# A change to a kernel

A Trainium2 kernel in raw Bass. Each change is traced through the code before it is run; then its result is given, and at the end why.

## The inputs

From the reference program:

~~~python
kernel_name = 'mk_seq_preln_d2_jaxref_r8_71c4a5'
~~~

The reference program's inputs, by name, type and shape:

~~~text
L0_attn_hidden_states: float32 [4, 512, 256]
L0_attn_W_in: float32 [4384, 256]
L0_attn_conv_w: float32 [2304, 4]
L0_attn_conv_b: float32 [2304]
L0_attn_dt_bias: float32 [32]
L0_attn_A_log: float32 [32]
L0_attn_D_param: float32 [32]
L0_attn_norm_w: float32 [2048]
L0_attn_W_out: float32 [256, 2048]
L0_ffn_w1: float32 [704, 256]
L0_ffn_w2: float32 [704, 256]
L0_ffn_w3: float32 [256, 704]
L1_attn_W_qkv: float32 [256, 768]
L1_attn_W_o: float32 [256, 256]
L1_ffn_gate_w: float32 [64, 256]
L1_ffn_e_bias: float32 [64]
L1_ffn_w1: float32 [64, 128, 256]
L1_ffn_w2: float32 [64, 256, 128]
L1_ffn_shared_up_w: float32 [512, 256]
L1_ffn_shared_down_w: float32 [256, 512]
~~~

## The kernel

This version passes the check below. Parts that the changes do not touch are left out, as marked.

~~~python
from contextlib import ExitStack
import numpy as np
import concourse.bass as bass
from concourse import mybir
ALU = mybir.AluOpType
ACT = mybir.ActivationFunctionType
AX = mybir.AxisListType
F32 = mybir.dt.float32
F16 = mybir.dt.float16
BF16 = mybir.dt.bfloat16
U32 = mybir.dt.uint32
P = 128
B, L, D = 4, 512, 256
T = L // P
KD = D // P
NTOK = B * L
# ... lines 17 to 25 left out
GK = GF // P
UNITS = T * G
FF = 704
FT = (FF + P - 1) // P
AH, AD = 16, 16
MROWS, BROWS = 3, 12
QPARTS, KPARTS = (0, 0, 1, 1, 0, 2), (0, 1, 0, 1, 2, 0)
# ... lines 33 to 39 stand in the diff
EG = E // NG
SCALE = 2.5
SH = 512
ST = SH // P
XW = D + E + 1
PAIRS = E // 2
# ... lines 46 to 48 left out
BLOCK_T = NTOK // P // BLOCKS
# ... lines 50 to 54 left out
class Signal:
    def __init__(self, sem, step, per_row, start):
        self.sem, self.step, self.per_row, self.start = sem, step, per_row, start
        self.total = 0
    def inc(self, instruction):
        self.total += 1
        instruction.then_inc(self.sem, self.step)
    def free_at_first(self, engine):
        for _ in range(self.start):
            self.inc(engine.drain())
    def upto(self, k, b=0):
        value = (self.start + k + b * self.per_row) * self.step
        assert value > 0
        return value
    def last(self):
        return self.total * self.step
class Router:
    def __init__(self, rt, eoh, ids, xnT):
# ... lines 73 to 82 left out
        self.s8, self.masked, self.sel, self.nos = tiles(1160, 32), tiles(1280, 256), tiles(1536, 256), tiles(1792, 32)
# ... lines 84 to 86 left out
def build(nc, a, per_row):
    with ExitStack() as ctx:
        signals = {}
        def sb(name, shape, dt=F32):
            return ctx.enter_context(nc.sbuf_tensor(name, shape, dt))
        def signal(name, step=1, start=0):
            s = Signal(ctx.enter_context(nc.semaphore(name)), step, per_row.get(name, 0), start)
            signals[name] = s
            return s
        pb = [ctx.enter_context(nc.psum_tensor(f"bank{i}", [P, 512], F32)) for i in range(8)]
        xslot = nc.dram_tensor("xslot", (1 + E * CAP + T * TOPK * P, XW), F32).ap()
        acc = nc.dram_tensor("acc", (SUMS * (NTOK + CAP), D), F32).ap()
# ... lines 99 to 102 left out
        wout = sb("wout", [P, INTER // P, D])
# ... lines 104 to 115 left out
        before = small["before"]
        slot0 = small["slot0"]
        noslot = small["noslot"]
        sum0 = small["sum0"]
        tokid, eps = small["tokid"], small["eps"]
        ffnw = sb("ffnw", [P, 3 * FT * P])
        w1q, w2q = (ffnw[:, i * FT * P:(i + 1) * FT * P].bitcast(F16).rearrange("p (k n) -> p k n", k=KD) for i in range(2))
# ... lines 123 to 129 stand in the diff
        xn = sb("xn", [P, T, D])
        xnT = sb("xnT", [P, KD, L])
        stats = sb("stats", [P, T, 6])
        mv = sb("mv", [P, T, 2])
# ... lines 134 to 142 left out
        def carve(buf, at, n, dt=F32):
# ... lines 144 to 177 left out
        pob = sb("pob", [P, T, D])
# ... lines 179 to 184 left out
        qks = carve(pool_a, 0, AH * L, BF16).rearrange("p (h s n) -> p h s n", s=2, h=AH)
        qs, ks = qks[:, :, 0], qks[:, :, 1]
        parts = [carve(pool_b, i * 1536, 1536, BF16).rearrange("p (s n) -> p s n", s=6) for i in range(2)]
        rest = [carve(pool_b, 3072 + i * L, L) for i in range(2)]
        vt = carve(pool_b, 4096, T * AH * AV).rearrange("p (t h n) -> p t h n", t=T, h=AH)
        pT = [carve(pool_c, at, 512) for at in (0, 512, 1024, 3840, 4352, 4864, 5376, 6144)]
        oT = [carve(pool_c, 3584 + i * P, P) for i in range(2)]
        yat = carve(pool_c, 1536, T * D).rearrange("p (t n) -> p t n", t=T)
        yT = carve(pool_c, 2560, KD * L).rearrange("p (k n) -> p k n", k=KD)
        wq = carve(pool_c, 6144, KD * D).rearrange("p (k n) -> p k n", k=KD)
        wk = carve(pool_c, 6656, KD * D).rearrange("p (k n) -> p k n", k=KD)
        wv = carve(pool_c, 7168, KD * D).rearrange("p (k n) -> p k n", k=KD)
        wo = carve(pool_c, 7680, KD * D).rearrange("p (k n) -> p k n", k=KD)
        nmax = sb("nmax", [P, T * AH])
        mrest = sb("mrest", [P, AQ])
        mparts = [sb(f"mparts{i}", [P, AQ, MROWS], BF16) for i in range(2)]
        rsums = sb("rsums", [P, AQ])
        wsel = xrow[:, :, D:D + E]
# ... lines 203 to 208 left out
        sd = carve(pool_b, 7168, ST * D).rearrange("p (k n) -> p k n", k=ST)
        slots = sb("slots", [P, T, 8], U32)
        WB = 8
        W1, W2 = 2 * KD * P, 2 * D
# ... lines 213 to 222 left out
        load_group = [g for g, n in enumerate(loads_of) for _ in range(n)]
# ... lines 224 to 230 left out
        ys = [carve(pool_b, 3616 + i * D, D) for i in range(WB)]
        target = [sb(f"target{i}", [P, 1], U32) for i in range(WB)]
        in_pool_c = pool_c.shape[1] // (BLOCK_T * D)
        part_sum = [[carve(pool_c, n * BLOCK_T * D, BLOCK_T * D) if n < in_pool_c
                     else joint[:, (n - in_pool_c) * BLOCK_T * D:(n - in_pool_c + 1) * BLOCK_T * D]
# ... lines 236 to 252 left out
        ln_stats, ln_rstd, ln_xn, ln_T, ln_done = (signal(n) for n in ("ln_stats", "ln_rstd", "ln_xn", "ln_T", "ln_done"))
# ... lines 254 to 263 left out
        yd_mm, yo_mm, ds_mm, yd_read, yo_read, S_ready = (signal(n) for n in ("yd_mm", "yo_mm", "ds_mm", "yd_read", "yo_read", "S_ready"))
        y_sum = signal("y_sum")
        g_ready, g_sq, ssq_mm, ssq_read, out_mm, po_read = (signal(n) for n in ("g_ready", "g_sq", "ssq_mm", "ssq_read", "out_mm", "po_read"))
        ms_mm, ms_ready, rms_rstd = signal("ms_mm"), signal("ms_ready"), signal("rms_rstd")
# ... lines 268 to 276 stand in the diff
            signal(n) for n in ("sel_ready", "w_ready", "pos_mm", "slots_ready", "out_ready", "cum_ready"))
        scattered, cleared = signal("scattered", 16), signal("cleared", 16)
        wm_loaded = [signal(f"wm_loaded{i}", 16) for i in range(len(loads_of))]
        xd_loaded = [signal(f"xd_loaded{i}", 16) for i in range(WB)]
# ... lines 281 to 291 left out
        attention_steps = []
        VALUES_BEHIND = 2
        of_group = [[n for n, u in enumerate(AUNITS) if u[0] == g] for g in range(len(AGROUPS))]
        for g in range(len(AGROUPS) + 2):
            ahead = of_group[g] if g < len(AGROUPS) else []
            behind = of_group[g - 2] if g >= 2 else []
            turns = max(len(ahead), len(behind))
# ... lines 299 to 305 stand in the diff
        for g in range(len(AGROUPS)):
            last = of_group[g][-1] + VALUES_BEHIND
            i = attention_steps.index(("exp", last)) + 1 if last < len(AUNITS) else len(attention_steps)
# ... lines 309 to 315 stand in the diff
        attention_steps.insert(attention_steps.index(("turn", 13)) + 1, ("normalize", 0))
        for i, n in ((9, 2), (5, 1), (0, 0)):
            attention_steps.insert(i, ("next", n))
        last_steps = [step for step in attention_steps if step != ("normalize", 0)]
        last_steps.insert(last_steps.index(("project", 0)) + 1, ("normalize", 0))
        last_steps.insert(last_steps.index(("turn", 13)) + 1, ("apply", 0))
        last_steps.insert(last_steps.index(("turn", 14)), ("turn norm", 0))
        of_pair_done = [max(g for g, (t, _) in enumerate(AGROUPS) if t // 2 == p) + 1 for p in range(2)]
        FIRST, LAST = -G, UNITS
        def ahead_of(s):
            g, r = s // T + 1, s % T
            if g >= G:
                return [], [], [], []
            x, z, turn = ([(kind, g, j) for j in range(GK)] for kind in "xzT")
            return [([], [x[0]], [x[1]], []), ([turn[0]], [x[2]], [z[0]], [turn[1]]),
                    ([turn[2]], [x[3]], [z[1]], []), ([turn[3]], [z[2]], [z[3]], [])][r]
# ... lines 332 to 340 left out
        def bank_of(tile):
            n = ring.index(tile)
# ... lines 343 to 362 left out
        def pair_count(b, n, p):
            return 2 * place(b, n) + p + 1
# ... lines 365 to 386 left out
        def load_sums(eng, g, copies):
            for q in copies:
                r0 = q * (NTOK + CAP) + g * BLOCK_T * P
                sums_loaded[g].inc(eng.dma_start(part_sum[g][q], acc[r0:r0 + BLOCK_T * P, :].rearrange("(p t) d -> p (t d)", t=BLOCK_T)))
        row_loads = [(wq, a["wq"]), (wk, a["wk"]), (wv, a["wv"]), (wo, a["wo"]), (pool_a[0:BROWS, :], a["rows"]),
                     (su, a["su"]), (sd, a["sd"])]
        wf = [carve(pool_a, i * 1536, 1536) for i in range(3)]
        masks = carve(pool_a, 4608, 2 * P)
# ... lines 395 to 399 left out
        def _(sp):
# ... lines 401 to 417 left out
            def load_tokens(n):
                for h in range(2):
                    r0 = 1 + (h * PAIRS + n) * CAP
                    xd_loaded[n % WB].inc(sp.dma_start(xd[n % WB][h * CAP:(h + 1) * CAP, :], xslot[r0:r0 + CAP, :]))
# ... lines 422 to 432 left out
            def load_dA(b, u):
# ... lines 434 to 436 left out
                elif b > 0 and u == 0:
                    sp.wait_ge(sT_mm.sem, sT_mm.upto(len(AUNITS), b - 1))
                elif b > 0:
# ... lines 440 to 442 left out
                for half in range(2):
                    h = g * GH + half * 4
                    dA_loaded[u % 2].inc(sp.dma_start(dA[u % 2][half], dA_rows[c:c + 1, h:h + 4, :].rearrange("o h k -> o (h k)").to_broadcast([P, 4 * P])))
            def load_dec(b, u):
# ... lines 447 to 449 left out
                elif b > 0:
                    sp.wait_ge(sd_mm.sem, sd_mm.upto(1, b - 1))
                for e in range(2):
                    dec_loaded[n % 2].inc(sp.dma_start(dbuf[n % 2][e * HP:(e + 1) * HP, :],
                                                       dec_rows[c:c + 1, e, g * GK:(g + 1) * GK, :].rearrange("o h k -> o (h k)").to_broadcast([HP, GK * P])))
# ... lines 455 to 457 left out
            def clear(i, n):
                for dst, width, rows_ in ((xslot[1:1 + E * CAP, :], XW, E * CAP), (acc[NTOK:, :], D, SUMS * (NTOK + CAP) - NTOK)):
                    lo, hi = (rows_ // P * k // n * P for k in (i, i + 1))
                    cleared.inc(sp.dma_start(dst[lo:hi, :].rearrange("(k p) w -> p k w", p=P),
                                             xrow[:, 0:1, 0:width].to_broadcast([P, (hi - lo) // P, width])))
            load_x(0)
            sp.wait_ge(pro_dve.sem, 2)
            for b in range(B):
                store_rows(b)
                for u in range(UNITS):
# ... lines 468 to 472 left out
                    elif u == T:
# ... lines 474 to 479 left out
                for dst, src in row_loads:
                    late_loaded.inc(sp.dma_start(dst, src))
                if b + 1 < B:
                    sp.wait_ge(ln_T.sem, ln_T.upto(pair_count(b, 1, 1)))
# ... lines 484 to 493 stand in the diff
            sp.wait_ge(v_mm.sem, v_mm.upto(T, b))
            load_weights(1)
            sp.wait_ge(pv_mm.sem, pv_mm.upto(len(AGROUPS), b))
            sp.wait_ge(wo_mm.sem, wo_mm.upto(2, b))
# ... lines 498 to 518 left out
        def _(act):
# ... lines 520 to 523 left out
            def at(s, k):
                act.wait_ge(s.sem, s.upto(k, b))
# ... lines 526 to 528 left out
            def warm(func):
                warmed.append(func)
                sa.activation(warm_out[0:1, len(warmed) - 1:len(warmed)], eps[0:1, 0:1], func)
            warmed = []
            def norm_copy(n, p_):
                dst = {1: h_hi, 3: routers[b].xnT}.get(n, xnT)
                act.wait_ge(ln_T.sem, ln_T.upto(pair_count(b, n, p_)))
                ln_done.inc(sa.activation(dst[:, :, p_ * 2 * P:(p_ + 1) * 2 * P], turned_bank(b, n, p_)[:, :].rearrange("p (k n) -> p k n", k=KD), ACT.Copy))
            def step_logs():
                at(dt_abs, 1)
                dt_log.inc(sa.activation(l_dt[:, :, :], u_dt[:, :, :], ACT.Exp, scale=-1.0))
                at(dt_log, 1)
                dt_log.inc(sa.activation(l_dt[:, :, :], l_dt[:, :, :], ACT.Ln, bias=1.0))
            def step_decays():
                at(a_ready, 1)
                dec_ready.inc(sa.activation(X[:, :, 0, :], a_[:, :, :], ACT.Exp))
                at(dec_mm, 1)
                dec_ready.inc(sa.activation(X[:, :, 1, :], pb[5][:, 2 * P:2 * P + T * H].rearrange("p (t h) -> p t h", t=T), ACT.Exp))
                dec_ready.inc(sa.activation(dec[:, :], pb[5][:, 2 * P + T * H:2 * P + 2 * T * H], ACT.Exp))
# ... lines 548 to 560 left out
            def silu(tile):
                _, g, j = tile
# ... lines 563 to 568 left out
            def skip_term(tile):
                _, g, j = tile
# ... lines 571 to 576 left out
            def gate(tile):
                _, g, j = tile
# ... lines 579 to 582 left out
            def turned(tile):
                _, g, j = tile
# ... lines 585 to 588 left out
                elif g == 1 and b > 0:
# ... lines 590 to 604 left out
            def read_squares(p_):
                at(ssq_mm, T * (G - 1) + 2 * p_ + 2)
                cols = slice(p_ * 2 * P, (p_ + 1) * 2 * P)
# ... lines 608 to 627 left out
            def ffn():
                warm(ACT.Sigmoid)
# ... lines 630 to 638 left out
            def qkv():
                for p_ in range(2):
                    norm_copy(2, p_)
                for m in range(5):
                    if m < 4:
                        at(qk_mm, m + 1)
                        part1.inc(sa.activation(parts[m // 2][:, m % 2 * 3, :], pb[2 + m][:, :], ACT.Copy, scale=1.0 if m % 2 else AD ** -0.5))
                    if m >= 1:
                        at(qk_rest, m)
                        part2.inc(sa.activation(parts[(m - 1) // 2][:, (m - 1) % 2 * 3 + 1, :], rest[(m - 1) % 2], ACT.Copy))
                for q in range(2):
# ... lines 650 to 656 stand in the diff
            def attention(coming):
                here = b
                for step, n in attention_steps if coming is not None else last_steps:
                    if step == "next":
                        if coming is not None and n != 1:
                            row(coming)
                            if n == 0:
                                step_logs()
# ... lines 665 to 671 stand in the diff
                        oT_done.inc(sa.activation(oT[n % 2], pb[4 + n % 2][:, 0:P], ACT.Copy))
                    elif step == "rows":
                        t, q = AGROUPS[n]
                        at(mT_mm, n + 1)
                        mrow_done.inc(sa.activation(qs[0:MROWS, q * AQ:(q + 1) * AQ, t * P:(t + 1) * P],
                                                    pb[7][0:MROWS, :].rearrange("p (h k) -> p h k", h=AQ), ACT.Copy))
                    elif step == "turn outputs":
                        turn_outputs(n)
                    elif step == "turn norm":
                        norm_copy(3, n)
                    elif step == "exp":
                        _, t, _, nh = AUNITS[n]
                        at(sT_mm, n + 1)
                        if n >= len(pT):
                            at(pv_mm, AUNITS[n - len(pT)][0] + 1)
                        exp_done.inc(sa.activation(pT[n % len(pT)][:, 0:nh * (t + 1) * P], pb[(2, 3, 6)[n % 3]][:, 0:nh * (t + 1) * P], ACT.Exp))
# ... lines 688 to 754 left out
            pro_act.inc(sa.activation(expA[:, :], expA[:, :], ACT.Exp))
# ... lines 756 to 765 left out
            for r in range(B):
                coming = r + 1 if r + 1 < B else None
                row(r)
                mixer_steps()
                ffn()
                qkv()
                if coming is not None:
                    row(coming)
# ... lines 774 to 779 stand in the diff
                else:
                    finish()
            def square(i):
                act.wait_ge(hT_mm.sem, hT_mm.upto(i + 1))
                act.wait_ge(y_mm.sem, y_mm.upto(max(i - 1, 0)))
                hq_ready.inc(sa.activation(hq[i % 2], pb[6 + i % 2][:, 0:P], ACT.Square))
            square(0)
            for i in range(PAIRS):
# ... lines 788 to 793 left out
                for h in range(2):
                    rows = slice(h * CAP, (h + 1) * CAP)
                    e = h * PAIRS + i
                    ins = sa.activation(y[rows, :], pb[4 + i % 2][rows, 0:D], ACT.Copy, scale=xd[i % WB][rows, D + e:D + e + 1])
# ... lines 798 to 803 left out
        def _(pe):
            mm = nc.tensor.matmul
            def transpose(out, in_, size=P):
                return nc.tensor.transpose(out, in_, ident[0:size, 0:size])
# ... lines 808 to 810 left out
            def at(s, k):
                pe.wait_ge(s.sem, s.upto(k, b))
# ... lines 813 to 815 left out
            def norm_T(n, p_):
# ... lines 817 to 820 left out
                ln_T.inc(last)
            def normed(n):
                pe.wait_ge(ln_done.sem, ln_done.upto(pair_count(b, n, 1)))
            def step_products():
                for t in range(T):
                    for k in range(KD):
                        last = mm(pb[5][:, t * H:(t + 1) * H], xnT[:, k, t * P:(t + 1) * P], win[:, k, DTC:DTC + H],
                                  start=(k == 0), stop=(k == KD - 1))
                dt_mm.inc(last)
            def step_sums():
                at(a_ready, 1)
                for s, m in enumerate((upto_, ones)):
                    last = mm(pb[5][:, 2 * P + s * T * H:2 * P + (s + 1) * T * H], m[:, :], a_[:, :, :].rearrange("p t h -> p (t h)"),
# ... lines 834 to 841 left out
            def unit_matrices():
                at(rows_ready, 1)
                for i in range(4):
                    last = mm(pb[4][:, i * P:(i + 1) * P], identb[:, :], identb[:, :], start=True, stop=True)
                ident_mm.inc(last)
            def products_bc():
                at(silu_done, 2)
                for c in range(T):
                    last = mm(pb[3][:, c * P:(c + 1) * P], BT[:, c * P:(c + 1) * P], CTm[:, c * P:(c + 1) * P], start=True, stop=True)
# ... lines 851 to 869 left out
            def turn_in(tile):
                _, g, j = tile
# ... lines 872 to 918 left out
            def stay_awake(times, bank):
                for _ in range(times):
                    mm(bank[:, :], identb[:, :], unread, start=True, stop=True)
            def mean_squares(p_):
                at(ssq_read, p_ + 1)
                for i in range(2):
                    t = 2 * p_ + i
                    last = mm(pb[p_][:, i:i + 1], ssqT[:, t * P:(t + 1) * P], selcol[:, :], start=True, stop=True)
# ... lines 927 to 950 left out
            def ffn():
# ... lines 952 to 955 left out
                for f in range(FT + 2):
                    if f < FT:
                        for side, w in enumerate((w1q, w2q)):
                            if f >= 2:
                                at(hid_done, f - 1)
                            for k in range(KD):
                                for part in (h_hi, h_lo):
                                    last = mm(pb[2 + 2 * side + f % 2][:, :], w[:, k, f * P:(f + 1) * P], part[:, k, :],
                                              start=(k == 0 and part is h_hi), stop=(k == KD - 1 and part is h_lo))
                            up_mm.inc(last)
                    if f >= 2:
                        at(hh_done, f - 1)
                        at(hl_done, f - 1)
                        for t in range(T):
                            for part in (hh, hl):
                                last = mm(pb[down_bank[t]][:, 0:D], part[:, f - 2, t * P:(t + 1) * P], w3q[:, f - 2, :],
# ... lines 972 to 974 left out
            def qkv():
                for p_ in range(2):
                    norm_T(2, p_)
                normed(2)
                at(late_loaded, len(row_loads))
                for m in range(4):
                    half, w = m // 2, (wq, wk)[m % 2]
                    for k in range(KD):
                        last = mm(pb[2 + m][:, :], w[:, k, half * P:(half + 1) * P], xnT[:, k, :], start=(k == 0), stop=(k == KD - 1))
                    qk_mm.inc(last)
                for t in range(T):
                    for k in range(KD):
                        last = mm(pb[6 + t // 2][:, (t % 2) * D:(t % 2 + 1) * D], xnT[:, k, t * P:(t + 1) * P], wv[:, k, :],
                                  start=(k == 0), stop=(k == KD - 1))
                    v_mm.inc(last)
# ... lines 990 to 999 stand in the diff
                    out = pb[n % 2][:, i * w:(i + 1) * w]
                    mm(out, qs[0:ROWS, h0 + i, t * P:(t + 1) * P], ks[0:ROWS, h0 + i, 0:w], start=True, stop=False)
                    last = mm(out[:, t * P:w], identb[:, :], maskb[:, :], start=False, stop=True)
                s_mm.inc(last)
            def maxima_rows(g):
                at(mp_done, g + 1)
                if g == 0:
                    at(v_done, 2)
                else:
                    at(mrow_done, g)
                for i in range(AQ):
                    last = mm(pb[7][0:MROWS, i * P:(i + 1) * P], mparts[g % 2][:, i, :], identb[:, :], start=True, stop=True)
                mT_mm.inc(last)
            def transposed_scores(n):
                g, t, h0, nh = AUNITS[n]
                w = (t + 1) * P
                bank = pb[(2, 3, 6)[n % 3]]
                at(mrow_done, g + 1)
                if n >= 3:
                    at(exp_done, n - 2)
                for i in range(nh):
# ... lines 1021 to 1033 stand in the diff
                    pe.wait_ge(dec_ready.sem, dec_ready.upto(3, b + 1))
                for kb in range(t + 1):
                    for h, (n, i) in enumerate(heads):
                        last = mm(pb[4 + g % 2][h * AV:(h + 1) * AV, 0:P], vt[:, kb, q * AQ + h, :],
                                  pT[n % len(pT)][:, (i * (t + 1) + kb) * P:(i * (t + 1) + kb + 1) * P], start=(kb == 0), stop=(kb == t))
                pv_mm.inc(last)
            def turn_outputs(p_):
                at(o_done, of_pair_done[p_])
                at(mrow_done, len(AGROUPS))
# ... lines 1043 to 1046 left out
            def project_out(p_):
                at(yT_done, p_ + 1)
                for i in range(2):
                    t = 2 * p_ + i
                    for k in range(KD):
                        last = mm(pb[t][:, 0:D], yT[:, k, t * P:(t + 1) * P], wo[:, k, :], start=(k == 0), stop=(k == KD - 1))
                wo_mm.inc(last)
            def turn(g):
                at(oT_done, g + 1)
                o_mm.inc(transpose(pb[4 + g % 2][:, P:2 * P], oT[g % 2]))
            def attention(coming):
# ... lines 1058 to 1060 left out
                for step, n in attention_steps if coming is not None else last_steps:
                    if step == "max":
                        scores(n)
                    elif step == "rows":
                        maxima_rows(n)
                    elif step == "exp":
                        transposed_scores(n)
                    elif step == "values":
                        weighted_values(n)
                    elif step == "turn":
                        turn(n)
                    elif step == "turn outputs":
                        turn_outputs(n)
                    elif step == "project":
                        project_out(n)
                    elif step == "turn norm":
                        norm_T(3, n)
                    elif step == "next" and n == 2 and coming is not None:
# ... lines 1079 to 1081 left out
            def router_logits(p_=None):
                lo, hi = tiles_of(p_)
                pe.wait_ge(ln_done.sem, ln_done.upto(pair_count(b, 3, hi // 2 - 1)))
                for t in range(lo, hi):
                    for k in range(KD):
                        last = mm(logit_bank(b, p_)[:, t * E:(t + 1) * E], routers[b].xnT[:, k, t * P:(t + 1) * P], gw[:, k, :],
                                  start=(k == 0), stop=(k == KD - 1))
                lg_mm.inc(last)
            def shared_up(f):
# ... lines 1091 to 1094 left out
                for k in range(KD):
                    last = mm(up_bank(b, f)[:, :], su[:, k, f * P:(f + 1) * P], routers[b].xnT[:, k, :], start=(k == 0), stop=(k == KD - 1))
                su_mm.inc(last)
            def shared_down(p_):
                if p_ == 0:
                    at(hs_ready, ST)
                for t in range(2 * p_, 2 * p_ + 2):
                    for f in range(ST):
                        last = mm(sum_bank(b, p_)[:, (t % 2) * D:(t % 2 + 1) * D], hs[:, f, t * P:(t + 1) * P], sd[:, f, :],
# ... lines 1104 to 1106 left out
            def positions(coming, p_=None):
                lo, hi = tiles_of(p_)
                at(cum_ready, nth_half(p_))
                for i in range(lo, hi):
                    out = position_bank(b, p_)[:, i * E:(i + 1) * E]
                    mm(out, before[:, :], routers[b].sel[:, i, :], start=True, stop=False)
                    last = mm(out, ones[:, :], cum[:, i, :], start=False, stop=True)
# ... lines 1114 to 1170 left out
            pro_pe.inc(mm(pb[7][:, 0:3], ones[:, :], absum, start=True, stop=True))
# ... lines 1172 to 1177 left out
            for r in range(B):
                coming = r + 1 if r + 1 < B else None
                row(r)
                mixer_steps()
# ... lines 1182 to 1187 stand in the diff
                    normed(0)
                    step_products()
                    row(r)
                attention(coming)
# ... lines 1192 to 1201 left out
            def hidden(i):
# ... lines 1203 to 1205 left out
                for k in range(KD):
                    for e in range(2):
                        last = mm(pb[2 + i % 2][e * CAP:(e + 1) * CAP, 0:P], xdT[i % 2][:, k, e * CAP:(e + 1) * CAP], w1m[i][:, e, k, :],
# ... lines 1209 to 1220 left out
            for i in range(PAIRS):
# ... lines 1222 to 1229 left out
                for e in range(2):
                    last = mm(pb[4 + i % 2][e * CAP:(e + 1) * CAP, 0:D], hq[i % 2][:, e * CAP:(e + 1) * CAP], w2m[i][:, e, :],
# ... lines 1232 to 1234 left out
        def _(dve):
# ... lines 1236 to 1239 left out
            def at(s, k):
                dve.wait_ge(s.sem, s.upto(k, b))
# ... lines 1242 to 1338 left out
            def mixer_steps():
                for s in range(LAST):
                    _, early, late, _ = ahead_of(s)
# ... lines 1342 to 1361 left out
            def ffn():
                for p_ in range(2):
                    dve.wait_ge(ln_done.sem, ln_done.upto(pair_count(b, 1, p_)))
                    cols = slice(p_ * 2 * P, (p_ + 1) * 2 * P)
                    h_lo_done.inc(v.tensor_tensor(h_lo[:, :, cols], pb[p_][:, :].rearrange("p (k n) -> p k n", k=KD), h_hi[:, :, cols], ALU.subtract))
                for f in range(FT):
# ... lines 1368 to 1372 left out
                    hid_done.inc(v.tensor_tensor(hid[f % 2], pb[4 + f % 2][:, :], sg[f % 2], ALU.mult))
                    at(hh_done, f + 1)
                    hl_done.inc(v.tensor_tensor(hl[:, f, :], hid[f % 2], hh[:, f, :], ALU.subtract))
            def add_ffn(t):
                at(down_mm, t + 1)
                link(v.tensor_tensor(xb[:, t, :], pb[down_bank[t]][:, 0:D], xb[:, t, :], ALU.add))
            def qkv():
                at(late_loaded, len(row_loads))
                for m in range(5):
                    if m < 4:
                        at(part1, m + 1)
                        if m >= 2:
                            at(part3, m - 1)
                        qk_rest.inc(v.scalar_tensor_tensor(out=rest[m % 2], in0=pb[2 + m][:, :], scalar=1.0 if m % 2 else AD ** -0.5,
                                                           in1=parts[m // 2][:, m % 2 * 3, :], op0=ALU.mult, op1=ALU.subtract))
                    if m >= 1:
                        at(part2, m)
                        i = (m - 1) % 2 * 3
                        part3.inc(v.tensor_tensor(parts[(m - 1) // 2][:, i + 2, :], rest[(m - 1) % 2], parts[(m - 1) // 2][:, i + 1, :],
                                                  ALU.subtract))
            def values_norm(g):
                t, q = AGROUPS[g]
                at(o_mm, g + 1)
                sums = pb[4 + g % 2][:, P:2 * P].rearrange("p (h w) -> p h w", h=AQ)
                if g >= 1:
                    at(o_done, g)
                link(v.reciprocal(rsums[:, :], sums[:, :, AD]))
                o_done.inc(v.tensor_tensor(yat[:, t, q * AQ * AD:(q + 1) * AQ * AD].rearrange("p (h w) -> p h w", h=AQ),
                                           sums[:, :, 0:AD], heads(rsums[:, :], AQ, AD), ALU.mult))
            def add_attention(p_):
                if p_ == 0:
                    if b == 0:
                        wait_cleared(dve)
                    else:
                        dve.wait_ge(scattered.sem, scattered.upto(T * TOPK, b - 1))
                at(wo_mm, p_ + 1)
# ... lines 1409 to 1417 stand in the diff
                        at(s_mm, n + 1)
                        src = pb[n % 2][:, 0:nh * w].rearrange("p (h k) -> p h k", h=nh)
                        max_done.inc(v.tensor_reduce(nmax[:, t * AH + h0:t * AH + h0 + nh], src, AX.X, ALU.max, negate=True))
                    elif step == "turn":
                        values_norm(n)
                    elif step == "normalize":
                        add_attention(0)
                    elif step == "apply":
                        norm_apply(3, 0)
                        norm_apply(3, 1)
                    elif step == "next" and n < 2 and coming is not None:
# ... lines 1429 to 1434 left out
            def group_maxima(p_=None):
# ... lines 1436 to 1438 left out
                link(v.tensor_tensor(r.sbi[:, lo:hi, :], r.sc[:, lo:hi, :], ebias[:, :].unsqueeze(1).to_broadcast([P, hi - lo, E]), ALU.add))
# ... lines 1440 to 1444 left out
            def best_groups(p_=None):
# ... lines 1446 to 1457 left out
                link(v.tensor_tensor(r.goh[:, lo:hi, :, :], iota8[:, :].unsqueeze(1).unsqueeze(3).to_broadcast([P, hi - lo, NG, TKG]),
                                     r.gif[:, lo:hi, 0:TKG].unsqueeze(2).to_broadcast([P, hi - lo, NG, TKG]), ALU.is_equal))
                gmask = r.gmask[:, lo:hi, :]
                link(v.tensor_reduce(gmask, r.goh[:, lo:hi, :, :], AX.X, ALU.add))
                link(v.tensor_scalar(gmask, gmask, BIG, -BIG, ALU.mult, ALU.add))
                link(v.tensor_tensor(r.masked[:, lo:hi, :].rearrange("p t (g e) -> p (t g) e", e=EG),
                                     r.sbi[:, lo:hi, :].rearrange("p t (g e) -> p (t g) e", e=EG),
                                     gmask.rearrange("p t g -> p (t g)").unsqueeze(2).to_broadcast([P, (hi - lo) * NG, EG]), ALU.add))
            def best_experts(p_=None):
# ... lines 1467 to 1470 left out
                for t in range(lo, hi):
                    last = v.max(r.em8[:, t, :], r.masked[:, t, :])
                link(last)
                settle(dve)
                for t in range(lo, hi):
                    last = v.max_index(r.ei[:, t, :], r.em8[:, t, :], r.masked[:, t, :])
                link(last)
                link(v.tensor_copy(r.eif[:, lo:hi, :], r.ei[:, lo:hi, :]))
                link(v.tensor_tensor(eoh, iota64[:, :].unsqueeze(1).unsqueeze(3).to_broadcast([P, hi - lo, E, TOPK]),
                                     r.eif[:, lo:hi, 0:TOPK].unsqueeze(2).to_broadcast([P, hi - lo, E, TOPK]), ALU.is_equal))
# ... lines 1481 to 1500 left out
            def expert_slots(p_=None):
# ... lines 1502 to 1507 left out
                link(v.tensor_tensor(sid, ppos, slot0[:, :].unsqueeze(1).to_broadcast([P, hi - lo, E]), ALU.add))
                link(v.tensor_tensor(sid, sid, kept, ALU.mult))
# ... lines 1510 to 1514 left out
                link(v.scalar_tensor_tensor(out=nos, in0=s8, scalar=0.0, in1=noslot[:, lo * 8:hi * 8], op0=ALU.is_equal, op1=ALU.mult))
# ... lines 1516 to 1573 left out
            v.tensor_copy(identb[:, :], ident[:, :])
            v.tensor_copy(xrow[:, 0, XW - 1:XW], small["empty"])
            for i in range(SETS):
                v.tensor_scalar(sum_at[:, i:i + 1], sum0[:, 0:1], float(2 * i * (NTOK + CAP)), None, ALU.add)
            for e in range(2):
                v.tensor_copy(dcol[e * HP:(e + 1) * HP, :], dpar[e * HP:(e + 1) * HP, e:H:2])
            last = v.tensor_reduce(selcol[:, :], ident[:, 0:P:32], AX.X, ALU.add)
# ... lines 1581 to 1587 stand in the diff
            pro_dve.inc(v.tensor_scalar(nthr, thr, -0.5, None, ALU.mult))
            dve.wait_ge(pro_dve.sem, 4)
            pro_dve.inc(v.tensor_scalar(thr, thr, 0.5, None, ALU.mult))
            dve.wait_ge(pro_dve.sem, 5)
# ... lines 1592 to 1600 left out
            between(None, 0)
            for r in range(B):
                coming = r + 1 if r + 1 < B else None
                row(r)
# ... lines 1605 to 1616 stand in the diff
                else:
                    finish()
            def take_tokens(i):
                dve.wait_ge(xdT_mm.sem, xdT_mm.upto(i + 1))
# ... lines 1621 to 1652 left out
        def _(pool):
            p = nc.gpsimd
            b = 0
            def at(s, k):
                pool.wait_ge(s.sem, s.upto(k, b))
# ... lines 1658 to 1664 left out
            def norm_rstd(n, tiles=range(T)):
                for t in tiles:
                    pool.wait_ge(ln_stats.sem, ln_stats.upto(tile_count(b, n, t)))
                    settle(pool)
                    link(p.tensor_scalar(vare[:, t:t + 1], mv[:, t, 1:2], 1.0, EPS, ALU.mult, ALU.add))
# ... lines 1670 to 1681 left out
            def chunk_products(u, half):
                c, hs_ = u % T, slice(half * 4, half * 4 + 4)
                at(L_ready, 2 * u + half + 1)
                M_ready.inc(p.tensor_tensor(M[u % 2][:, hs_, :], Lx[:, hs_, :],
                                            cbm[:, c * P:(c + 1) * P].unsqueeze(1).to_broadcast([P, 4, P]), ALU.mult))
# ... lines 1687 to 1752 left out
            pro_pool.inc(p.tensor_tensor(wout[:, :, :], wout[:, :, :], normw[:, :].unsqueeze(2).to_broadcast([P, INTER // P, D]), ALU.mult))
            for r in range(B):
# ... lines 1755 to 1759 left out
                v_ones.inc(p.memset(vt[:, :, :, AD:AV], 1.0))
# ... lines 1761 to 1764 left out
                for g in range(len(AGROUPS)):
# ... lines 1766 to 1788 left out
def constants():
    r = np.arange(P)
    upto = (r[:, None] <= r[None, :]).astype(np.float32)
    q, k = np.arange(L, dtype=np.float32), np.arange(L, dtype=np.float32)
    slopes = (2.0 ** (-8.0 / np.arange(1, AH + 1, dtype=np.float32))).astype(np.float32)
    def parts(v):
        out = []
        for _ in range(3):
            bits = np.ascontiguousarray(v).view(np.uint32)
            out.append(((bits + 0x7FFF + (bits >> 16 & 1)) & 0xFFFF0000).astype(np.uint32).view(np.float32))
            v = v - out[-1]
        return out
    qrows, krows = np.zeros((BROWS, AH, L), np.float32), np.ones((BROWS, AH, L), np.float32)
    for i, (at_q, slope) in enumerate(zip(parts(-slopes[:, None] * q[None, :]), parts(slopes))):
# ... lines 1803 to 1806 left out
    rows = (np.stack([qrows, krows], 2).reshape(BROWS, -1).view(np.uint32) >> 16).astype(np.uint16)
    mask = np.where(r[None, :] > r[:, None], -BIG, 0.0).astype(np.float32)
    rep = lambda v: np.ascontiguousarray(np.broadcast_to(np.asarray(v, np.float32), (P, len(v))))
    c = dict(ident=np.eye(P, dtype=np.float32), upto=upto, after=np.ascontiguousarray(1 - upto),
             before=(upto - np.eye(P, dtype=np.float32)), ones=np.ones((P, P), np.float32),
             rows=rows.view(np.float32),
             iota8=rep(np.arange(NG)), iota64=rep(np.arange(E)), slot0=rep(1 + CAP * np.arange(E)),
             eps=np.full((P, 1), EPS, np.float32),
             tokid=np.arange(NTOK, dtype=np.float32).reshape(-1, P).T.copy(),
             noslot=(1 + E * CAP + (r[:, None, None] + P * (TOPK * np.arange(T)[None, :, None] + np.arange(8)[None, None, :]))
                        ).reshape(P, -1).astype(np.float32),
             empty=(NTOK + r[:, None] % CAP).astype(np.float32),
             sum0=((r[:, None] // CAP + 2 * np.arange(2)[None, :]) * (NTOK + CAP)).astype(np.float32))
    return dict(rows=c["rows"], masks=np.concatenate([mask, mask.T], 1), consts=np.concatenate([c[n] for n in CONSTS], 1))
def layouts(i):
# ... lines 1822 to 1828 stand in the diff
        return out
    def rep(v):
        return np.ascontiguousarray(np.broadcast_to(v, (P, len(v))))
    flat = lambda w: np.ascontiguousarray(w.reshape(P, -1))
    wqkv = i["L1_attn_W_qkv"]
    out = dict(
        x=np.ascontiguousarray(i["L0_attn_hidden_states"]), win=tiles(i["L0_attn_W_in"].T),
        convw=np.ascontiguousarray(i["L0_attn_conv_w"].reshape(CT, P, TAPS).transpose(1, 0, 2)),
        convb=np.ascontiguousarray(i["L0_attn_conv_b"].reshape(CT, P).T),
        dtb=rep(i["L0_attn_dt_bias"]), alog=rep(i["L0_attn_A_log"]), dpar=rep(i["L0_attn_D_param"]),
        normw=np.ascontiguousarray(i["L0_attn_norm_w"].reshape(-1, P).T), wout=tiles(i["L0_attn_W_out"].T),
        w1=flat(tiles(padded(i["L0_ffn_w1"].T, D, FT * P))), w2=flat(tiles(padded(i["L0_ffn_w2"].T, D, FT * P))),
        w3=flat(tiles(padded(i["L0_ffn_w3"].T, FT * P, D))),
        wq=tiles(by_place(wqkv[:, 0:D])), wk=tiles(by_place(wqkv[:, D:2 * D])), wv=tiles(wqkv[:, 2 * D:]), wo=tiles(i["L1_attn_W_o"]),
        gw=tiles(i["L1_ffn_gate_w"].T), ebias=rep(i["L1_ffn_e_bias"]),
        su=tiles(i["L1_ffn_shared_up_w"].T), sd=tiles(i["L1_ffn_shared_down_w"].T),
        w1m=np.ascontiguousarray(i["L1_ffn_w1"].reshape(E, P, KD, P).transpose(0, 3, 2, 1)),
        w2m=np.ascontiguousarray(i["L1_ffn_w2"].transpose(0, 2, 1)))
    out["params"] = np.concatenate([out.pop(n).reshape(P, -1) for n in PARAMS], 1)
    return out
def kernel(**inputs):
    from concourse import bacc
    from concourse.bass_utils import run_bass_kernel_spmd
    arrays = {**layouts({k: np.asarray(v) for k, v in inputs.items()}), **constants()}
    def program(per_trip):
        nc = bacc.Bacc("TRN2", target_bir_lowering=False, num_devices=1)
        aps = {n: nc.dram_tensor(f"in_{n}", x.shape, F32, kind="ExternalInput").ap() for n, x in arrays.items()}
        aps["out"] = nc.dram_tensor("out", (B, L, D), F32, kind="ExternalOutput").ap()
        return nc, build(nc, aps, per_trip)
    _, counts = program({})
# ... lines 1859 to 1862 left out
~~~

## The check

Each version is built for the chip and then run in the instruction-level simulator with its race detector on. The run must end, and the outputs must be finite and agree with the reference within bounds. A version can fail by a data race, a semaphore race, a deadlock, NaN or inf, wrong values, a read of memory that it has not written, or a refusal by the build. The simulator fills memory that was never written with NaN and refuses most reads of bytes that still belong to an earlier tile.

## Change 1, to the kernel above

~~~diff
--- before.py
+++ after.py
@@ -33,7 +33,7 @@
 ROWS = BROWS + len(QPARTS) * AD
 AV = 2 * AD
 AQ = 4
-AGROUPS = [(t, q) for half in range(2) for t in range(T) for q in range(half * 2, half * 2 + 2)]
+AGROUPS = [(t, q) for q in range(2) for t in range(T)] + [(t, q) for t in range(T) for q in (2, 3)]
 AUNITS = [(g, t, q * AQ + h, T // (t + 1) or 1) for g, (t, q) in enumerate(AGROUPS)
           for h in range(0, AQ, T // (t + 1) or 1)]
 E, TOPK, NG, TKG, CAP = 64, 6, 8, 4, 64
@@ -123,7 +123,7 @@
         w3q = ffnw[:, 2 * FT * P:3 * FT * P].bitcast(F16).rearrange("p (f n) -> p f n", f=FT)
         identb = sb("identb", [P, P], BF16)
         maskb = sb("maskb", [P, P], BF16)
-        maskTb = sb("maskTb", [P, P], BF16)
+        allowed = sb("allowed", [P, P])
         cum = sb("cum", [P, T + 1, E])
         xrow = sb("xrow", [P, T, XW])
         xb = sb("xb", [P, T, D])
@@ -268,9 +268,9 @@
         up_mm, sig_done, hid_done, hh_done, hl_done, down_mm = (signal(n) for n in ("up_mm", "sig_done", "hid_done", "hh_done", "hl_done", "down_mm"))
         qk_mm, part1, part2, part3, qk_rest, v_mm, v_done, v_ones = (
             signal(n) for n in ("qk_mm", "part1", "part2", "part3", "qk_rest", "v_mm", "v_done", "v_ones"))
-        stacked = [signal(f"stacked{i}", 16) for i in range(2)]
-        s_mm, max_done, mp_done, mT_mm, mrow_done, sT_mm, exp_done, pv_mm, oT_done, o_mm, o_done = (
-            signal(n) for n in ("s_mm", "max_done", "mp_done", "mT_mm", "mrow_done", "sT_mm", "exp_done", "pv_mm", "oT_done", "o_mm", "o_done"))
+        stacked = [signal(f"stacked{i}", 16) for i in range(AQ)]
+        s_mm, max_done, mp_done, mT_mm, mrow_done, sT_mm, exp_done, masked, pv_mm, oT_done, o_mm, o_done = (
+            signal(n) for n in ("s_mm", "max_done", "mp_done", "mT_mm", "mrow_done", "sT_mm", "exp_done", "masked", "pv_mm", "oT_done", "o_mm", "o_done"))
         yT_mm, yT_done, wo_mm = (signal(n) for n in ("yT_mm", "yT_done", "wo_mm"))
         lg_mm, sc_ready, su_mm, sr_ready, hs_ready, sd_mm = (signal(n) for n in ("lg_mm", "sc_ready", "su_mm", "sr_ready", "hs_ready", "sd_mm"))
         sel_ready, w_ready, pos_mm, slots_ready, out_ready, cum_ready = (
@@ -299,7 +299,7 @@
             for i in range(turns):
                 if i < len(ahead):
                     attention_steps.append(("max", ahead[i]))
-                if i == min(1, turns - 1) and 1 <= g <= len(AGROUPS):
+                if i == turns // 2 and 1 <= g <= len(AGROUPS):
                     attention_steps.append(("rows", g - 1))
                 if i < len(behind):
                     attention_steps.append(("exp", behind[i]))
@@ -309,7 +309,8 @@
             attention_steps.insert(i, ("values", g))
         for g in range(len(AGROUPS)):
             i = attention_steps.index(("values", g))
-            attention_steps.insert(min(i + 5, len(attention_steps)), ("turn", g))
+            attention_steps.insert(i + 1, ("copy", g))
+            attention_steps.insert(min(i + 6, len(attention_steps)), ("turn", g))
         i = attention_steps.index(("rows", len(AGROUPS) - 1))
         attention_steps.insert(i + 5, ("turn outputs", 0))
         attention_steps.insert(i + 8, ("project", 0))
@@ -484,10 +485,11 @@
                     xnext_loaded.inc(sp.dma_start(pob[:, :, :], rows_of(a["x"], b + 1)))
                 for half in range(2):
                     sp.wait_ge(part3.sem, part3.upto(2 * half + 2, b))
-                    for i, (qp, kp) in enumerate(zip(QPARTS, KPARTS)):
-                        r0, kp = BROWS + i * AD, kp + 3
-                        stacked[half].inc(sp.dma_start(qks[r0:r0 + AD, half * 8:half * 8 + 8],
-                                                       parts[half][:, qp:kp + 1:kp - qp, :]))
+                    for q in (2 * half, 2 * half + 1):
+                        rows_ = slice(q % 2 * (P // 2), (q % 2 + 1) * (P // 2))
+                        for i, (qp, kp) in enumerate(zip(QPARTS, KPARTS)):
+                            r0, kp = BROWS + i * AD, kp + 3
+                            stacked[q].inc(sp.dma_start(qks[r0:r0 + AD, q * AQ:(q + 1) * AQ], parts[half][rows_, qp:kp + 1:kp - qp, :]))
             b = B - 1
             sp.wait_ge(out_mm.sem, out_mm.upto(UNITS, b))
             sp.wait_ge(down_mm.sem, down_mm.upto(T, b))
@@ -650,7 +652,6 @@
                     at(v_mm, 2 * q + 2)
                     v_done.inc(sa.activation(vt[:, 2 * q:2 * q + 2, :, 0:AD],
                                              pb[6 + q][:, :].rearrange("p (t h n) -> p t h n", t=2, h=AH), ACT.Copy))
-                warm(ACT.Exp)
             def turn_outputs(p_):
                 at(yT_mm, p_ + 1)
                 yT_done.inc(sa.activation(yT[:, :, p_ * 2 * P:(p_ + 1) * 2 * P], pb[7][:, :].rearrange("p (k n) -> p k n", k=KD), ACT.Copy))
@@ -665,7 +666,7 @@
                             else:
                                 step_decays()
                             row(here)
-                    elif step == "turn":
+                    elif step == "copy":
                         at(pv_mm, n + 1)
                         if n >= 2:
                             at(o_mm, n - 1)
@@ -774,6 +775,7 @@
                     for p_ in range(2):
                         norm_copy(0, p_)
                     row(r)
+                warm(ACT.Exp)
                 attention(coming)
                 if coming is not None:
                     between(r, coming)
@@ -990,10 +992,8 @@
             def scores(n):
                 g, t, h0, nh = AUNITS[n]
                 w = (t + 1) * P
-                if n == 0:
-                    at(stacked[0], len(QPARTS))
-                if g == 2 * T:
-                    at(stacked[1], len(QPARTS))
+                if AGROUPS[g] in ((0, 0), (0, 1), (0, 2), (0, 3)):
+                    at(stacked[AGROUPS[g][1]], len(QPARTS))
                 if n >= 2:
                     at(max_done, n - 1)
                 for i in range(nh):
@@ -1021,13 +1021,12 @@
                     for kb in range(t + 1):
                         out = bank[:, i * w + kb * P:i * w + (kb + 1) * P]
                         last = mm(out, ks[0:ROWS, h0 + i, kb * P:(kb + 1) * P], qs[0:ROWS, h0 + i, t * P:(t + 1) * P],
-                                  start=True, stop=(kb < t))
-                    last = mm(out, identb[:, :], maskTb[:, :], start=False, stop=True)
+                                  start=True, stop=True)
                 sT_mm.inc(last)
             def weighted_values(g):
                 t, q = AGROUPS[g]
                 heads = [(n, i) for n in of_group[g] for i in range(AUNITS[n][3])]
-                at(exp_done, of_group[g][-1] + 1)
+                at(masked, of_group[g][-1] + 1)
                 if g >= 2:
                     at(o_done, g - 1)
                 if g == 1 and b + 1 < B:
@@ -1182,6 +1181,7 @@
                 ffn()
                 qkv()
                 if coming is not None:
+                    at(qk_rest, 4)
                     row(coming)
                     for p_ in range(2):
                         norm_T(0, p_)
@@ -1409,9 +1409,18 @@
                 for t in range(2 * p_, 2 * p_ + 2):
                     link(v.tensor_tensor(xb[:, t, :], pb[t][:, 0:D], xb[:, t, :], ALU.add))
                     norm_stats(3, t)
+            def mask_weights(n):
+                _, t, _, nh = AUNITS[n]
+                at(exp_done, n + 1)
+                diagonal = pT[n % len(pT)][:, 0:nh * (t + 1) * P].rearrange("p (h k) -> p h k", h=nh)[:, :, t * P:(t + 1) * P]
+                masked.inc(v.tensor_tensor(diagonal, diagonal, allowed[:, :].unsqueeze(1).to_broadcast([P, nh, P]), ALU.min))
             def attention(coming):
                 here = b
                 for step, n in attention_steps if coming is not None else last_steps:
+                    if step == "exp" and n >= 1:
+                        mask_weights(n - 1)
+                        if n == len(AUNITS) - 1:
+                            mask_weights(n)
                     if step == "max":
                         _, t, h0, nh = AUNITS[n]
                         w = (t + 1) * P
@@ -1581,7 +1590,7 @@
             pro_dve.inc(last)
             dve.wait_ge(w_ffn_loaded.sem, 16 * len(ffn_loads))
             v.tensor_copy(maskb[:, :], masks[:, 0:P])
-            v.tensor_copy(maskTb[:, :], masks[:, P:2 * P])
+            v.tensor_scalar(allowed[:, :], masks[:, P:2 * P], 0.0, 3.0e38, ALU.is_ge, ALU.mult)
             dve.wait_ge(pro_pe.sem, 1)
             pro_dve.inc(v.tensor_scalar(thr, pb[7][:, 0:3], 1.0 / (FF * D), 1e-8, ALU.mult, ALU.add))
             dve.wait_ge(pro_dve.sem, 3)
@@ -1605,12 +1614,13 @@
                 mixer_steps()
                 ffn()
                 norm(2, add_ffn)
-                qkv()
                 if coming is not None:
+                    dve.wait_ge(ln_T.sem, ln_T.upto(pair_count(r, 2, 1)))
                     row(coming)
                     dve.wait_ge(xnext_loaded.sem, xnext_loaded.upto(coming + 1))
                     norm(0)
                     row(r)
+                qkv()
                 attention(coming)
                 if coming is not None:
                     between(r, coming)
@@ -1822,7 +1832,7 @@
     def tiles(w):
         return np.ascontiguousarray(w.reshape(-1, P, w.shape[1]).transpose(1, 0, 2))
     def by_place(w):
-        return np.ascontiguousarray(w.reshape(D, 2, AH // 2, AD).transpose(0, 1, 3, 2)).reshape(D, D)
+        return np.ascontiguousarray(w.reshape(D, AQ, AH // AQ, AD).transpose(0, 1, 3, 2)).reshape(D, D)
     def padded(w, rows, cols):
         out = np.zeros((rows, cols), np.float32)
         out[:w.shape[0], :w.shape[1]] = w
~~~

### Trace

1. The hunks, in the diff's order:
- `AGROUPS` is reordered and `AUNITS` follows it.
- bf16 `maskTb` is replaced by fp32 `allowed` (+256 bytes per partition).
- `stacked` grows to four semaphores and `masked` is added.
- `("rows", g - 1)` moves to `turns // 2`.
- A `("copy", g)` step is added, and `turn` moves from +5 to +6.
- SP stacks per quarter.
- ACT's `warm(ACT.Exp)` moves, and its oT copy runs at `copy`.
- `scores` waits on `stacked[q]`.
- `transposed_scores` drops the mask matmul, and `weighted_values` waits on `masked`.
- PE gains `at(qk_rest, 4)`.
- DVE gains `mask_weights`, builds `allowed`, and runs `norm(0)` before `qkv()`.
- `by_place` groups heads by four.

2. Groups and units. Groups 0..7 are (0..3,0),(0..3,1), then (0,2),(0,3),(1,2),(1,3),(2,2),(2,3),(3,2),(3,3). Units per group are 1,2,4,4,1,2,4,4,1,1,2,2,4,4,4,4, so 44 units. Group 13 is units 32-35, group 14 is 36-39 and group 15 is 40-43. The last group with t<2 is 11, so `of_pair_done` is 12 and 16. This is consistent.

3. Does the quarter stacking match the weights? A column is now q\*64 + ad\*4 + j. Quarter q sits on partitions (q%2)\*64..+63 of `parts[q//2]`, and the destination [16, 4, 2, 512] walks ad, j, s, n in the same order. Each semaphore gets six DMAs of 16 per batch, and PE waits for all six at groups 0, 4, 8 and 9, before the quarter's first score. It matches.

4. Masking. `allowed` is 3.0e38 where `mask.T` is 0, else 0. It is written in the prologue on DVE, and `min` with SBUF operands is legal there. `mask_weights(n-1)` waits for `exp_done` n, and values wait for `masked` of the group's last unit. A `pT` slot is rewritten only after `pv_mm`, which follows `masked`. Can exp overflow? The steepest slope is 2^-0.5, and 0.707\*127 = 89.8 exceeds about 88.7, so masked entries may be +inf. `min(inf, 0)` is 0, so outputs stay finite. Whether an intermediate inf is reported is not settled by the code; it remains a risk.

5. Moving `norm(0)` ahead of DVE `qkv()`. `xn` is still read by PE for norm 2, and the new wait on `ln_T` for (r, 2, 1) covers that. Banks 2-5 are read by DVE up to `qk_rest` 4, each after `part1`, and PE waits for this before `norm_T(0)`. Nothing printed makes `norm(0)` depend on DVE `qkv`. The moved `warm` writes one cell as before, once per row. No fault here.

6. Step order, early and middle. Around groups 8 and 9 the list is: max28, exp24, turn7, V8, copy8, max29, exp25, V9, copy9, max30, turn8, rows11, max31, turn9, max32, exp26, max33, exp27, V10. V10 needs `o_done` 9, that is turn 8, which comes earlier. V9 needs turn 7, which lands just before V8. For the first trips: exp2, V0, copy0, max9, rows2, max10, max11, turn0. exp12 needs V2, placed after exp8. These waits are met.

7. The tail. Block 16 has no ahead units and 36-39 behind, so `turns` is 4 and rows15 enters at i=2: exp36, exp37, rows15, exp38, exp39; block 17 adds exp40..exp43. V13 follows exp37 (35+2) and V14 follows exp41. `insert(i + 6)` for turn 13 counts V13, copy13, rows15, exp38, exp39, exp40, turn13. With R the index of rows15, turn13 is at R+4.
`attention_steps.insert(i + 5, ("turn outputs", 0))` puts it at R+5, moving exp41 to R+6 and V14 to R+7. `insert(i + 8, ("project", 0))` gives R+8. So turn13 now precedes project 0.
In the old list, rows15 preceded exp37 and turn used +5: rows15, exp37, V13, exp38, exp39, turn outputs 0, exp40, exp41, project 0, turn13. Project came first.

8. Does the ordinary list survive this? `normalize` is put after turn13, before project 0. DVE waits there for `wo_mm` 1. PE must first pass turn outputs, exp41 (`exp_done` 39) and V14 (`masked` 40). `mask_weights(39)` ran at exp40, before `normalize`, and V14's `o_done` 13 is turn 12, also earlier. ACT reaches turn outputs after exp40 and the yT copy releases project 0. The first three batches pass this point.

9. The last batch. `last_steps` removes `normalize` and reinserts it after `("project", 0)`. Then `last_steps.insert(last_steps.index(("turn", 13)) + 1, ("apply", 0))` puts `apply` after turn13. The DVE order becomes turn13, apply, exp41 (mask 40), project, normalize. `apply` calls `norm_apply(3, 0)` and `norm_apply(3, 1)`, while `norm_stats(3, t)` for tiles 0 and 1 is inside `add_attention(0)`, run by the later `normalize`.
Pool's `norm_rstd` prints `pool.wait_ge(ln_stats.sem, ...)` for each tile, so the rstd of norm 3 cannot arrive before those stats. The body of `norm_apply` is left out; it needs that rstd, and the printed signal `ln_rstd` is its evident source. DVE then waits on Pool, and Pool waits on stats queued behind that wait on the same DVE queue. PE also stops at its later `masked` waits. The Trainium skill (VectorE/ScalarE queue rules) states strict FIFO for DVE, so the later `normalize` cannot overtake.

10. Weighing. The inverted `apply`/`normalize` order in `last_steps` is fixed when the list is built and is met on every schedule in batch 3. The possible inf of step 4 comes earlier in time, but is harmless to the outputs through `min`. Stacking, mask and bank reuse close. The forecast is a hang in the last batch's attention: DVE in `norm_apply(3, 0)`, Pool on `ln_stats`.

Verdict before the run: it deadlocks (chance of passing: 7 in 100).

### Result

The version produced NaN or inf.

~~~text
NonfiniteError: dt.float32@bank2_set:[[512, 128], [1, 512]]_acted has 125 nonfinite elements, 0.19073486328125%
~~~

## Trying a fix

Step 4 found this overflow and left it as a risk: `pb[2]`, here `bank2`, feeds unmasked scores to `ACT.Exp`, and 125 of its 128 × 512 results (0.1907%) are nonfinite. The mask must precede the exponential. Step 9's `apply` before `normalize` is mended too.

~~~diff
--- before.py
+++ after.py
@@ -320,5 +320,5 @@
         last_steps = [step for step in attention_steps if step != ("normalize", 0)]
         last_steps.insert(last_steps.index(("project", 0)) + 1, ("normalize", 0))
-        last_steps.insert(last_steps.index(("turn", 13)) + 1, ("apply", 0))
+        last_steps.insert(last_steps.index(("turn", 14)), ("apply", 0))
         last_steps.insert(last_steps.index(("turn", 14)), ("turn norm", 0))
         of_pair_done = [max(g for g, (t, _) in enumerate(AGROUPS) if t // 2 == p) + 1 for p in range(2)]
@@ -683,5 +683,5 @@
                     elif step == "exp":
                         _, t, _, nh = AUNITS[n]
-                        at(sT_mm, n + 1)
+                        at(masked, n + 1)
                         if n >= len(pT):
                             at(pv_mm, AUNITS[n - len(pT)][0] + 1)
@@ -1027,5 +1027,5 @@
                 t, q = AGROUPS[g]
                 heads = [(n, i) for n in of_group[g] for i in range(AUNITS[n][3])]
-                at(masked, of_group[g][-1] + 1)
+                at(exp_done, of_group[g][-1] + 1)
                 if g >= 2:
                     at(o_done, g - 1)
@@ -1412,14 +1412,12 @@
             def mask_weights(n):
                 _, t, _, nh = AUNITS[n]
-                at(exp_done, n + 1)
-                diagonal = pT[n % len(pT)][:, 0:nh * (t + 1) * P].rearrange("p (h k) -> p h k", h=nh)[:, :, t * P:(t + 1) * P]
-                masked.inc(v.tensor_tensor(diagonal, diagonal, allowed[:, :].unsqueeze(1).to_broadcast([P, nh, P]), ALU.min))
+                at(sT_mm, n + 1)
+                diagonal = pb[(2, 3, 6)[n % 3]][:, 0:nh * (t + 1) * P].rearrange("p (h k) -> p h k", h=nh)[:, :, t * P:(t + 1) * P]
+                masked.inc(v.tensor_tensor(diagonal, diagonal, allowed[:, :].unsqueeze(1).to_broadcast([P, nh, P]), ALU.add))
             def attention(coming):
                 here = b
                 for step, n in attention_steps if coming is not None else last_steps:
-                    if step == "exp" and n >= 1:
-                        mask_weights(n - 1)
-                        if n == len(AUNITS) - 1:
-                            mask_weights(n)
+                    if step == "exp":
+                        mask_weights(n)
                     if step == "max":
                         _, t, h0, nh = AUNITS[n]
@@ -1591,5 +1589,5 @@
             dve.wait_ge(w_ffn_loaded.sem, 16 * len(ffn_loads))
             v.tensor_copy(maskb[:, :], masks[:, 0:P])
-            v.tensor_scalar(allowed[:, :], masks[:, P:2 * P], 0.0, 3.0e38, ALU.is_ge, ALU.mult)
+            v.tensor_copy(allowed[:, :], masks[:, P:2 * P])
             dve.wait_ge(pro_pe.sem, 1)
             pro_dve.inc(v.tensor_scalar(thr, pb[7][:, 0:3], 1.0 / (FF * D), 1e-8, ALU.mult, ALU.add))
~~~

DVE adds 0 or `-BIG` to the diagonal blocks in PSUM, so `ACT.Exp` sees no positive masked score. Each exp step runs PE, DVE, ACT through `sT_mm`, `masked`, `exp_done`; the bank is rewritten only after `exp_done`. `apply` now follows `normalize` and precedes `turn norm`. No new semaphore or space is needed. The main risk is a second fault in the left-out norm, Pool or bank-assignment lines that the early stop hid. Chance of passing: 72 in 100.

The patched version passed the check.

The run confirms that masking in PSUM before `ACT.Exp` cures the fault for the check; the patched version was not run on a chip. The mask stays on DVE, off PE, but gives up its place after the exponential and the one-step lag that masked unit n - 1 at exp step n, and `ALU.min` becomes `ALU.add`. The `apply` hunk was not tested alone, so its need is not proven. The try's "must precede" is too strict: by arithmetic, a bound on the masked scores before `Exp` would also keep its result finite (not run).

## Why change 1 failed

The rule is the check's own: outputs must be finite, NaN or inf is a failure, and by the message this reaches an activation's result, so a later `ALU.min` comes too late. Before the change, the `maskTb` matmul put -BIG on future scores before `Exp`. By the code, a chip's output would likely be unharmed by these infinities: any non-NaN value under `ALU.min` with 0 gives at most 0, and `Exp` gives no negative value. Not run.

On a chip. Only the checker objects to this; by the code and the pages no harm to the result on a chip follows (not run).

The trace in hindsight. Step 4 was right that "masked entries may be +inf", but left "Whether an intermediate inf is reported is not settled by the code". The check lists NaN or inf as a failure beside wrong values, and the message shows that it covers an activation's result. Step 4 also counted only the bias, to which query-key terms add. Step 10 conceded that this comes "earlier in time", yet ranked it below the hang because it is "harmless to the outputs". Batch 0 reaches `Exp` before batch 3 can build any wait cycle, so the order alone put the nonfinite value ahead of the hang.

Steps 7 and 9 stand on a recount: `turn` 13 lands at R+4 and `project` 0 at R+8, so `apply` precedes `normalize` in `last_steps`. The patched version removes that by placing `apply` just before `turn norm`. The hang is likely a real second fault that the earlier stop hid; the body of `norm_apply`, on which it rests, is left out, and no run shows it.

To carry over. When a change moves a mask from before an exponential to after it, bound the unmasked exponent (here the steepest slope times tile distance, plus score spread) against about 88.7, and count an infinity that is later clamped as a failure if the check covers intermediates.
